# A change to a kernel

A Trainium2 kernel in raw Bass. Each change is traced through the code before it is run; then its result is given, and at the end why.

## The inputs

From the reference program:

~~~python
kernel_name = 'mk_xattn_seq_d1_seqx_r2_d9de99'
~~~

The reference program's inputs, by name, type and shape:

~~~text
x: float32 [16, 512, 1024]
ctx_2048: float32 [16, 512, 1024]
L0_xattn_theta_w: float32 [256, 512]
L0_xattn_theta_b: float32 [256]
L0_xattn_phi_w: float32 [256, 512]
L0_xattn_phi_b: float32 [256]
L0_xattn_g_w: float32 [256, 512]
L0_xattn_g_b: float32 [256]
L0_xattn_w_w: float32 [512, 256]
L0_xattn_w_b: float32 [512]
L0_xattn_bn_gamma: float32 [512]
L0_xattn_bn_beta: float32 [512]
L0_xattn_bn_mean: float32 [512]
L0_xattn_bn_var: float32 [512]
~~~

## The kernel

This version passes the check below. Parts that the changes do not touch are left out, as marked.

~~~python
from contextlib import ExitStack
import concourse.bass as bass
from concourse import mybir
F32 = mybir.dt.float32
F32R = mybir.dt.float32r
BF16 = mybir.dt.bfloat16
ALU = mybir.AluOpType
ACT = mybir.ActivationFunctionType
P = 128
EPS = 1e-5
def xattn_kernel(nc, x, ctx_in, theta_w, theta_b, phi_w, phi_b, g_w, g_b, w_w, w_b,
                 bn_gamma, bn_beta, bn_mean, bn_var, out):
    B, C, N = x.shape
    CI = theta_w.shape[0]
    KC = C // P
    KI = CI // P
    HALF = 512
    NH = N // HALF
    CH = N // P
    QT = 4
    QN = N // QT
    NK = C // 32
    RING = 4
    assert CH * 32 == QN and NH * HALF == N
    HELD = [(0, 0), (0, 1), (0, 2), (1, 1), (1, 2), (1, 3), (2, 2), (2, 3), (3, 0), (3, 3)]
    UPPER = len(HELD) * P
    BANK_SPAN = [(0, 3 * P), (3 * P, 6 * P), (6 * P, UPPER)]
    LOWER = [(3, 2), (0, 3), (1, 0), (2, 1), (3, 1), (2, 0)]
    TURNED_EARLY = [(0, 0, 0), (1, 1, 0), (2, 2, 0), (3, 1, 1), (4, 2, 1), (6, 2, 2), (8, 0, 3)]
    TURNED_LATE = [(5, 3, 1), (7, 3, 2), (9, 3, 3)]
    LAST_OF_BANK = (2, 5, 9)
    PLAIN = [(0, 3, 0), (3, 6, 5), (6, 9, 10), (9, 10, 15)]
    TURN_COLUMNS = [(0, 3), (0, 1), (0, 1, 2), (1, 2, 3)]
    TURN_FIRST = [0, 2, 4, 7]
    TURN_GROUPS = [(0, 7), (7, 10)]
    GRAM_COLUMNS = [slice(0, 3), slice(1, 4), slice(2, 4), slice(0, 4, 3)]
    GRAM_PLACES = [(0, 3), (3, 6), (6, 8), (8, 10)]
    GRAM_TURNED = [slice(0, 5, 2), slice(3, 8, 2), slice(6, 9, 2), slice(1, 10, 8)]
    ACT_MOVES = [(a, d) for a in (2, 3) for d in range(4) if a != d] + [(1, 0)]
    DVE_MOVES = [(a, d) for a in range(4) for d in range(4) if (a, d) not in ACT_MOVES]
    T_BANK = [0, 1, 2, 0]
    Q_BANK = [1, 2]
    T_ORDER = [2, 3, 1, 0]
    WARM_UP = 14
    NW = 5
    NO = KC * NH
    NT = KI * NH
    with ExitStack() as ctx:
        def sb(name, shape, dt=F32):
            return ctx.enter_context(nc.sbuf_tensor(name, shape, dt))
        def sem(name):
            return ctx.enter_context(nc.semaphore(name))
        x_sb = [sb(f"x_sb{p}", [P, KC, N]) for p in range(2)]
        ctx_sb = sb("ctx_sb", [P, NK, QN])
        ctxT = sb("ctxT", [P, RING, C])
# ... lines 56 to 62 left out
        gram_lo = sb("gram_lo", [P, UPPER], F32R)
        low_hi = sb("low_hi", [P, len(LOWER), P], F32R)
        low_lo = sb("low_lo", [P, len(LOWER), P], F32R)
        stage = sb("stage", [P, UPPER])
        mt = sb("mt", [P, KC, C], F32R)
# ... lines 68 to 72 left out
        wp_lo = sb("wp_lo", [P, KC, CI], F32R)
        z_hi = sb("z_hi", [P, KC, C], F32R)
        z_lo = sb("z_lo", [P, KC, C], F32R)
        phi_nat = sb("phi_nat", [P, KI, C])
        zb_row = sb("zb_row", [P, C])
        bp_row = sb("bp_row", [P, CI])
        ctx_sum = sb("ctx_sum", [P, C])
        fold = sb("fold", [P, C])
        sum_parts = sb("sum_parts", [P, C], F32R)
        ident = sb("ident", [P, P])
        ident_r = sb("ident_r", [P, P], F32R)
        ones_r = sb("ones_r", [P, P], F32R)
        junk = sb("junk", [P, KI, C], BF16)
        s_col = sb("s_col", [P, KC])
        p1_raw = sb("p1_raw", [P, KI])
        p1 = sb("p1", [P, KI])
        vec_rows = sb("vec_rows", [3 * KC + 3 * KI, P])
        vec_cols = sb("vec_cols", [P, 3 * KC + 3 * KI])
        bt_col, bp_col, bg_col = (vec_cols[:, 3 * KC + i * KI:3 * KC + (i + 1) * KI] for i in range(3))
        nbp_col = sb("nbp_col", [P, KI])
        tmp = sb("tmp", [P, 8, KC])
        const = sb("const", [P, KC])
        scale = sb("scale", [P, KC])
        def f(ap):
            return ap.bitcast(F32)
        m_flat = mt[:, :, :].rearrange("p a b -> p (a b)")
# ... lines 99 to 109 left out
        VECTORS = (w_b, bn_beta, bn_mean, theta_b, phi_b, g_b)
        def load_first_ctx(eng, parts, half):
            src = ctx_in[0].rearrange("(k q) (a n) -> a q k n", q=32, a=QT)
            cols = slice(half * (QN // 2), (half + 1) * (QN // 2))
            for a in parts:
                eng.dma_start(ctx_sb[32 * a:32 * a + 32, :, cols], src[a][:, :, cols]).then_inc(in_first[half], 16)
        def load_vectors(eng, which):
            for i in which:
                v = VECTORS[i]
                row = sum(u.shape[0] // P for u in VECTORS[:i])
                eng.dma_start(vec_rows[row:row + v.shape[0] // P, :],
                              v.rearrange("(m p) -> m p", p=P)).then_inc(in_vec, 16)
        def turned_ctx(b, c):
            return first_half[:, c - RING, :] if first(b) and c >= RING else ctxT[:, c % RING, :]
        gbank = [ctx.enter_context(nc.psum_tensor(f"gbank{i}", [P, HALF], F32)) for i in range(3)]
        wbank = [ctx.enter_context(nc.psum_tensor(f"wbank{i}", [P, HALF], F32)) for i in range(NW)]
        GRAM_BANK = [gbank[1], gbank[2], gbank[0], wbank[4]]
        FIRST_M_BANK = [wbank[4], wbank[1], wbank[2], wbank[0]]
        W_BANK = [wbank[3], wbank[4]]
        NORM_BANK = VEC_BANK = wbank[3]
        TP_BANK = [wbank[1], wbank[2], wbank[0], wbank[3]]
        S_BANK = wbank[3]
        Z_BANK = [wbank[1], wbank[2], wbank[4], wbank[0]]
        ZB_BANK = wbank[3]
        LOW_BANK = [wbank[4], wbank[0]]
        TH_BANK = [[wbank[1], wbank[2]], [wbank[4], wbank[0]]]
        LAST_PIECES = [(0, HALF, wbank[1]), (HALF, HALF // 2, wbank[2]), (HALF + HALF // 2, HALF // 2, wbank[3])]
        OUT_BANK = [[wbank[1], wbank[2]], [wbank[3], gbank[0]], [wbank[4], wbank[0]], [wbank[1], wbank[2]]]
        in_w1, in_w2, in_w3, in_vec, in_bp = (sem(n) for n in ("in_w1", "in_w2", "in_w3", "in_vec", "in_bp"))
        in_w4 = sem("in_w4")
        in_ctx = [sem(f"in_ctx{h}") for h in range(2)]
        in_x = [sem(f"in_x{p}") for p in range(2)]
        stored = sem("stored")
        ident_done, ones_done, ident_r_made = sem("ident_done"), sem("ones_done"), sem("ident_r_made")
        vec_step = sem("vec_step")
        vec_turned, vec_taken = sem("vec_turned"), sem("vec_taken")
# ... lines 146 to 151 left out
        w_scaled, wide_made = sem("w_scaled"), sem("wide_made")
        w_turned, w_taken = sem("w_turned"), sem("w_taken")
        tp_turned, tp_hi_made, tp_taken = sem("tp_turned"), sem("tp_hi_made"), sem("tp_taken")
        z_done, z_hi_made, z_taken = sem("z_done"), sem("z_hi_made"), sem("z_taken")
        ctxT_made = sem("ctxT_made")
        ctxT_hi_made = sem("ctxT_hi_made")
        ctxT_lo_made = sem("ctxT_lo_made")
        ctxT_used = sem("ctxT_used")
        sum_moved, sum_split, sum_packed = sem("sum_moved"), sem("sum_split"), sem("sum_packed")
        x_hi_made, x_lo_made = sem("x_hi_made"), sem("x_lo_made")
        gram_chunk = sem("gram_chunk")
        gram_row = sem("gram_row")
        m_done, m_made = sem("m_done"), sem("m_made")
        row_turned = sem("row_turned")
        moved_by_dve, moved_by_act = sem("moved_by_dve"), sem("moved_by_act")
        gram_f32 = sem("gram_f32")
        gram_hi_made, gram_lo_made = sem("gram_hi_made"), sem("gram_lo_made")
        low_done, low_hi_made, low_lo_made = (sem(n) for n in ("low_done", "low_hi_made", "low_lo_made"))
        s_done, s_made, s_taken = (sem(n) for n in ("s_done", "s_made", "s_taken"))
        th_done, th_hi_made, th_lo_made = (sem(n) for n in ("th_done", "th_hi_made", "th_lo_made"))
        t_done, t_taken, t_hi_made, t_lo_made = (sem(n) for n in ("t_done", "t_taken", "t_hi_made", "t_lo_made"))
# ... lines 173 to 175 left out
        def held(tile, j, i):
            at = HELD.index((j, i)) * P
            return tile[:, at:at + P]
        def gram_block(up, low, j, i):
            return held(up, j, i) if (j, i) in HELD else low[:, LOWER.index((j, i)), :]
        def gram_bank(place):
            i = min(place // 3, 2)
            at = place * P - BANK_SPAN[i][0]
            return gbank[i][:, at:at + P]
        def blocks(ap, j):
            if j < KC - 1:
                return ap[:, GRAM_COLUMNS[j].start * P:GRAM_COLUMNS[j].stop * P]
            return ap.rearrange("p (k q) -> p k q", q=P)[:, GRAM_COLUMNS[j], :]
        def move(eng_copy, g, a, d):
            lo, hi_ = TURN_GROUPS[g]
            return eng_copy(turned_home[32 * d:32 * d + 32, lo:hi_, 32 * a:32 * a + 32],
                            turned_here[32 * a:32 * a + 32, lo:hi_, 32 * d:32 * d + 32])
        def first(b):
            return isinstance(b, int) and b == 0
        def batches(eng, body):
            body(0, 0, 0, True, True)
            body(1, 0, 1, True, True)
            with eng.Fori(1, B // 2 - 1) as t:
                body(2 * t, t, 0, True, True)
                body(2 * t + 1, t, 1, True, True)
            body(B - 2, B // 2 - 1, 0, True, False)
            body(B - 1, B // 2 - 1, 1, False, False)
        block = ctx.enter_context(nc.Block())
        @block.sync
        def _(sp):
            def load_ctx(b, half):
                src = ctx_in[b].rearrange("(k q) (a n) -> a q k n", q=32, a=QT)
                cols = slice(half * (QN // 2), (half + 1) * (QN // 2))
                for a in range(QT):
                    sp.dma_start(ctx_sb[32 * a:32 * a + 32, :, cols], src[a][:, :, cols]).then_inc(in_ctx[half], 16)
            def load_x(b, par):
                sp.dma_start(x_sb[par][:, :, :], x[b].rearrange("(m p) n -> p m n", p=P)).then_inc(in_x[par], 16)
            sp.dma_start(norm_rows[KC:2 * KC, :], bn_var.rearrange("(m p) -> m p", p=P)).then_inc(in_norm, 16)
            load_first_ctx(sp, (0, 1), 0)
            load_first_ctx(sp, (0, 1), 1)
            load_vectors(sp, range(0, 3))
            sp.dma_start(w_nat, w_w.rearrange("(m p) c -> p m c", p=P)).then_inc(in_w1, 16)
            load_x(0, 0)
            sp.dma_start(theta_nat, theta_w.rearrange("(k p) c -> p k c", p=P)).then_inc(in_w4, 16)
            sp.dma_start(phi_nat[:, :, :], phi_w.rearrange("(k p) c -> p k c", p=P)).then_inc(in_w3, 16)
            sp.dma_start(g_nat, g_w.rearrange("(k p) c -> p k c", p=P)).then_inc(in_w2, 16)
            sp.dma_start(bp_row[:, :], phi_b.partition_broadcast(P)).then_inc(in_bp, 16)
            sp.wait_ge(ctxT_made, RING)
            load_ctx(1, 0)
            sp.wait_ge(ctxT_made, CH)
            load_ctx(1, 1)
            sp.wait_ge(zb_done, 1)
            sp.wait_ge(first_lo, CH)
            sp.wait_ge(ctxT_used, CH)
            load_x(1, 1)
            def body(b, half, par, nxt, nxt2):
                if nxt2:
                    sp.wait_ge(ctxT_made, CH * b + (CH + RING))
                    load_ctx(b + 2, 0)
                    sp.wait_ge(ctxT_made, CH * b + 2 * CH)
                    load_ctx(b + 2, 1)
                for m in range(KC if nxt else KC - 1):
                    sp.wait_ge(work_free, NO * b + NH * (m + 1))
                    sp.dma_start(out[b].rearrange("(m p) n -> m p n", p=P)[m], x_sb[par][:, m, :]).then_inc(stored, 16)
                if not nxt:
                    m = KC - 1
                    for i, (a, n, bank) in enumerate(LAST_PIECES):
                        sp.wait_ge(work_free, NO * b + (NH * m + i + 1))
                        sp.dma_start(out[b].rearrange("(m p) n -> p m n", p=P)[:, m, a:a + n],
                                     x_sb[par][:, m, a:a + n]).then_inc(stored, 16)
                if nxt2:
                    sp.wait_ge(stored, b * (16 * KC) + 16 * KC)
                    load_x(b + 2, par)
            batches(sp, body)
            sp.wait_ge(stored, 16 * (KC * B - 1 + len(LAST_PIECES)))
        @block.gpsimd
        def _(pool):
            nc.gpsimd.memset(ident[:, :], 0.0).then_inc(ident_done, 1)
            pool.wait_ge(ident_done, 1)
            nc.gpsimd.affine_select(out=ident[:, :], in_=ident[:, :], compare_op=ALU.not_equal, fill=1.0, base=0,
                                    pattern=[[-1, P]], channel_multiplier=1).then_inc(ident_done, 1)
            nc.gpsimd.memset(ones_r[:, :].bitcast(F32), 1.0).then_inc(ones_done, 1)
            nc.gpsimd.memset(x_hi[:, 0, 0:HALF].bitcast(F32), 1.0).then_inc(ones_done, 1)
            def lo_part(b, c, sem_):
                nc.gpsimd.tensor_tensor(ctxT_lo[:, c, :], turned_ctx(b, c), f(ctxT_hi[:, c, :]),
                                        ALU.subtract).then_inc(sem_, 1)
            def sum_up(b, c):
                src = turned_ctx(b, c)
                if c == 0:
                    nc.gpsimd.tensor_copy(ctx_sum[:, :], src).then_inc(ctxT_used, 1)
                else:
                    pool.wait_ge(ctxT_used, CH * b + c)
                    nc.gpsimd.tensor_tensor(ctx_sum[:, :], ctx_sum[:, :], src, ALU.add).then_inc(ctxT_used, 1)
            def sum_rest(b):
                pool.wait_ge(ctxT_used, CH * b + CH)
                pool.wait_ge(sum_moved, b + 1)
                up = slice(0, P // 2)
                nc.gpsimd.tensor_tensor(sum_parts[up, :], ctx_sum[up, :], fold[up, :], ALU.add).then_inc(sum_split, 1)
                nc.gpsimd.tensor_tensor(ctx_sum[up, :], ctx_sum[up, :], fold[up, :], ALU.add).then_inc(sum_split, 1)
                pool.wait_ge(sum_split, 3 * b + 2)
                nc.gpsimd.tensor_tensor(fold[up, :], ctx_sum[up, :], f(sum_parts[up, :]),
                                        ALU.subtract).then_inc(sum_split, 1)
            def prep_ctx(b):
                pool.wait_ge(sum_split, 3 * b)
                for c in range(CH):
                    pool.wait_ge(ctxT_hi_made, CH * b + (c + 1))
                    lo_part(b, c, ctxT_lo_made)
                    sum_up(b, c)
            def prep_x(b, par):
                for k in range(KC):
                    pool.wait_ge(x_hi_made, KC * b + (k + 1))
                    nc.gpsimd.tensor_tensor(x_lo[:, k, :], x_sb[par][:, k, :], f(x_hi[:, k, :]),
                                            ALU.subtract).then_inc(x_lo_made, 1)
            for c in range(CH):
                pool.wait_ge(ctxT_hi_made, c + 1)
                lo_part(0, c, first_lo)
            for c in range(CH):
                sum_up(0, c)
            for k in (2, 3):
                pool.wait_ge(x_hi_made, k + 1)
                nc.gpsimd.tensor_tensor(x_lo[:, k, :], x_sb[0][:, k, :], f(x_hi[:, k, :]),
                                        ALU.subtract).then_inc(first_x_lo_pool, 1)
            sum_rest(0)
            def body(b, half, par, nxt, nxt2):
                if nxt:
                    prep_ctx(b + 1)
                    prep_x(b + 1, 1 - par)
                    sum_rest(b + 1)
            batches(pool, body)
        @block.scalar
        def _(act):
            def hi(dst, src, sem_):
                nc.scalar.activation(dst, src, ACT.Copy).then_inc(sem_, 1)
            def ctx_hi(b, c):
                act.wait_ge(ctxT_made, CH * b + (c + 1))
                hi(ctxT_hi[:, c, :], turned_ctx(b, c), ctxT_hi_made)
            def prep_x(b, half, par):
                act.wait_ge(in_x[par], 16 * half + 16)
                for k in range(KC):
                    hi(x_hi[:, k, :], x_sb[par][:, k, :], x_hi_made)
            def move_sum(b):
                act.wait_ge(ctxT_used, CH * b + CH)
                nc.scalar.activation(fold[0:P // 2, :], ctx_sum[P // 2:P, :], ACT.Copy).then_inc(sum_moved, 1)
            def pack_sum(b):
                act.wait_ge(sum_split, 3 * b + 3)
                hi(sum_parts[P // 2:P, :], fold[0:P // 2, :], sum_packed)
            act.dma_start(norm_rows[0:KC, :], bn_gamma.rearrange("(m p) -> m p", p=P)).then_inc(in_norm, 16)
            load_first_ctx(act, (2, 3), 0)
            act.wait_ge(ident_done, 2)
            nc.scalar.activation(tmp[:, 7, :], ident[:, 0:KC], ACT.Sqrt)
            load_first_ctx(act, (2, 3), 1)
            act.wait_ge(vec_step, 1)
            nc.scalar.activation(tmp[:, 1, :], tmp[:, 0, :], ACT.Sqrt).then_inc(root_done, 1)
            load_vectors(act, range(3, 6))
            hi(ident_r[:, :], ident[:, :], ident_r_made)
            for c in range(CH):
                ctx_hi(0, c)
            act.wait_ge(scale_made, 1)
            act.wait_ge(in_w1, 16)
            for m in range(KC):
                nc.scalar.activation(w_nat[:, m, :], w_nat[:, m, :], ACT.Identity,
                                     scale=scale[:, m:m + 1]).then_inc(w_scaled, 1)
            act.wait_ge(ones_done, 1)
            act.wait_ge(vec_taken, 1)
            for k in range(KI):
                nc.scalar.activation(bg_wide[:, k, :], f(ones_r[:, :]), ACT.Identity,
                                     scale=bg_col[:, k:k + 1]).then_inc(wide_made, 1)
            def first_x_hi(k):
                hi(x_hi[:, k, :], x_sb[0][:, k, :], x_hi_made)
            def first_gram_hi(i):
                a, z = BANK_SPAN[i]
                act.wait_ge(gram_f32, i + 1)
                hi(gram_hi[:, a:z], stage[:, a:z], gram_hi_made)
            def z_hi_part(j):
                act.wait_ge(z_done, j + 1)
                hi(z_hi[:, j, :], Z_BANK[j][:, :], z_hi_made)
            act.wait_ge(in_x[0], 16)
            first_x_hi(0)
            first_x_hi(1)
            for i in range(KC):
                act.wait_ge(m_done, min(i + 1, KC - 1))
                if i == KC - 1:
                    act.wait_ge(gram_chunk, CH)
                hi(mt[:, i, :], FIRST_M_BANK[i][:, :], m_made)
            for g, dst in enumerate((wt_hi[:, 0:2, :], wt_hi[:, 2:4, :], wp_hi[:, 0:2, :], wp_hi[:, 2:4, :])):
                act.wait_ge(tp_turned, g + 1)
                hi(dst, TP_BANK[g][:, :].rearrange("p (k c) -> p k c", k=2), tp_hi_made)
            first_x_hi(2)
            first_gram_hi(0)
            first_gram_hi(1)
            z_hi_part(0)
            first_gram_hi(2)
            first_x_hi(3)
            for j in range(1, KC):
                z_hi_part(j)
            move_sum(0)
            def body(b, half, par, nxt, nxt2):
                def next_hi(c):
                    if nxt:
                        act.wait_ge(gram_chunk, CH * b + (c + 1))
                        ctx_hi(b + 1, c)
                def move_turned():
                    def copy(dst, src):
                        return nc.scalar.activation(dst, src, ACT.Copy)
                    for g in range(len(TURN_GROUPS)):
                        act.wait_ge(row_turned, KC * b + ((3, 4)[g] - KC))
                        for a, d in ACT_MOVES:
                            move(copy, g, a, d).then_inc(moved_by_act, 1)
                def gram_hi_part(i):
                    a, z = BANK_SPAN[i]
                    act.wait_ge(gram_f32, 3 * b + (i + 1))
                    hi(gram_hi[:, a:z], stage[:, a:z], gram_hi_made)
                if not first(b):
                    move_turned()
                    pack_sum(b)
                    gram_hi_part(0)
                    gram_hi_part(1)
                    gram_hi_part(2)
                    next_hi(0)
                    next_hi(1)
                    next_hi(2)
                for g in range(2):
                    act.wait_ge(low_done, 2 * b + (g + 1))
                    hi(low_hi[:, 3 * g:3 * g + 3, :],
                       LOW_BANK[g][:, 0:3 * P].rearrange("p (j c) -> p j c", j=3), low_hi_made)
                if first(b):
                    pack_sum(b)
                def theta(m):
                    for h in range(NH):
                        act.wait_ge(th_done, NT * b + (NH * m + h + 1))
                        nc.scalar.activation(th_hi[:, m, h * HALF:(h + 1) * HALF], TH_BANK[m][h][:, :],
                                             ACT.Identity, bias=bt_col[:, m:m + 1]).then_inc(th_hi_made, 1)
                if not first(b):
                    next_hi(3)
                theta(0)
                if first(b):
                    for c in range(RING):
                        next_hi(c)
                else:
                    next_hi(4)
                    next_hi(5)
                for r, m in enumerate(T_ORDER):
                    act.wait_ge(t_taken, KC * b + (r + 1))
                    hi(t_hi[:, m, :], stage[:, r * CI:(r + 1) * CI], t_hi_made)
                if first(b):
                    next_hi(4)
                    next_hi(5)
                else:
                    next_hi(6)
                    next_hi(7)
                for k in range(KI):
                    act.wait_ge(q_taken, KI * b + (k + 1))
                    hi(q_hi[:, k, :], gbank[Q_BANK[k]][:, :], q_hi_made)
                theta(1)
                if first(b):
                    next_hi(6)
                    next_hi(7)
                if nxt:
                    prep_x(b + 1, half + (1 if par else 0), 1 - par)
                    move_sum(b + 1)
            batches(act, body)
        @block.vector
        def _(dve):
            steps = [0]
            def chain(ins):
                steps[0] += 1
                ins.then_inc(vec_step, 1)
                dve.wait_ge(vec_step, steps[0])
            def transpose_chunk(b, c):
                if not first(b):
                    if isinstance(b, int) and b == 1 and c < RING:
                        dve.wait_ge(ctxT_used, c + 1)
                    else:
                        dve.wait_ge(ctxT_used, CH * b + (c + 1 - RING))
                nc.vector.transpose(turned_ctx(b, c).rearrange("p (k q) -> p k q", q=32),
                                    ctx_sb[:, :, 32 * c:32 * c + 32]).then_inc(ctxT_made, 1)
            wb_, beta_, mean_ = (vec_cols[:, i * KC:(i + 1) * KC] for i in range(3))
            gamma_, var_ = NORM_BANK[:, 0:KC], NORM_BANK[:, KC:2 * KC]
            ve, root, r0, r2, r3, r4, wm = (tmp[:, i, :] for i in range(7))
            dve.wait_ge(norm_turned, 1)
            chain(nc.vector.tensor_scalar(ve, var_, EPS, None, ALU.add))
            dve.wait_ge(root_done, 1)
            chain(nc.vector.reciprocal(r0, root))
            chain(nc.vector.tensor_tensor(r2, r0, r0, ALU.mult))
            chain(nc.vector.tensor_tensor(r3, r2, ve, ALU.mult))
            chain(nc.vector.tensor_scalar(r4, r3, -0.5, 1.5, ALU.mult, ALU.add))
            chain(nc.vector.tensor_tensor(r2, r0, r4, ALU.mult))
            chain(nc.vector.tensor_tensor(r0, r2, gamma_, ALU.mult))
            nc.vector.tensor_scalar(scale[:, :], r0, 1.0 / N, None, ALU.mult).then_inc(scale_made, 1)
            for h in range(2):
                dve.wait_ge(in_first[h], 16 * QT)
                for c in range(RING):
                    transpose_chunk(0, h * RING + c)
            dve.wait_ge(vec_turned, 1)
            nc.vector.tensor_copy(vec_cols[:, :], VEC_BANK[:, 0:3 * KC + 3 * KI]).then_inc(vec_taken, 1)
            def gram_sum(b, i):
                a, z, m = PLAIN[i]
                g = min(i, 2)
                if i < 3:
                    dve.wait_ge(gram_row, 3 * b + (i + 1))
                at = a * P - BANK_SPAN[g][0]
                ins = nc.vector.tensor_tensor(stage[:, a * P:z * P], gbank[g][:, at:at + (z - a) * P],
                                              f(m_flat[:, m * P:(m + z - a) * P]), ALU.add)
                if i != 2:
                    ins.then_inc(gram_f32, 1)
# ... lines 481 to 494 left out
                def move_group(g):
                    dve.wait_ge(row_turned, KC * b + ((3, 4)[g] - KC))
                    for a, d in DVE_MOVES:
                        move(nc.vector.tensor_copy, g, a, d).then_inc(moved_by_dve, 1)
# ... lines 499 to 503 left out
            def gram_row_sum(b, j):
                if j == 0:
                    dve.wait_ge(moved_by_dve, 2 * len(DVE_MOVES) * b)
                    dve.wait_ge(moved_by_act, 2 * len(ACT_MOVES) * b)
                if j < KC - 1:
                    dve.wait_ge(gram_row, 3 * b + (j + 1))
# ... lines 510 to 517 left out
            def gram_lo_part(b, i):
                a, z = BANK_SPAN[i]
                dve.wait_ge(gram_hi_made, 3 * b + (i + 1))
                nc.vector.tensor_tensor(gram_lo[:, a:z], stage[:, a:z], f(gram_hi[:, a:z]),
                                        ALU.subtract).then_inc(gram_lo_made, 1)
            def first_x_lo_part(k):
                dve.wait_ge(x_hi_made, k + 1)
                nc.vector.tensor_tensor(x_lo[:, k, :], x_sb[0][:, k, :], f(x_hi[:, k, :]),
                                        ALU.subtract).then_inc(first_x_lo, 1)
            def z_lo_part(j):
                dve.wait_ge(z_hi_made, j + 1)
                nc.vector.tensor_tensor(z_lo[:, j, :], Z_BANK[j][:, :], f(z_hi[:, j, :]),
                                        ALU.subtract).then_inc(z_taken, 1)
            first_x_lo_part(0)
            first_x_lo_part(1)
# ... lines 533 to 535 left out
            for g, (dh, dl) in enumerate(((wt_hi[:, 0:2, :], wt_lo[:, 0:2, :]), (wt_hi[:, 2:4, :], wt_lo[:, 2:4, :]),
                                          (wp_hi[:, 0:2, :], wp_lo[:, 0:2, :]), (wp_hi[:, 2:4, :], wp_lo[:, 2:4, :]))):
                dve.wait_ge(tp_hi_made, g + 1)
                nc.vector.tensor_tensor(dl, TP_BANK[g][:, :].rearrange("p (k c) -> p k c", k=2), f(dh),
                                        ALU.subtract).then_inc(tp_taken, 1)
            for i in range(len(PLAIN)):
                gram_sum(0, i)
# ... lines 543 to 549 left out
            gram_lo_part(0, 2)
            def body(b, half, par, nxt, nxt2):
                def next_ctx():
                    dve.wait_ge(in_ctx[0], b * (16 * QT) + 16 * QT)
                    for c in range(RING):
                        transpose_chunk(b + 1, c)
# ... lines 556 to 563 left out
                for g in range(2):
                    dve.wait_ge(low_hi_made, 2 * b + (g + 1))
                    nc.vector.tensor_tensor(low_lo[:, 3 * g:3 * g + 3, :],
                                            LOW_BANK[g][:, 0:3 * P].rearrange("p (j c) -> p j c", j=3),
                                            f(low_hi[:, 3 * g:3 * g + 3, :]),
                                            ALU.subtract).then_inc(low_lo_made, 1)
                def theta(m):
                    for h in range(NH):
                        dve.wait_ge(th_hi_made, NT * b + (NH * m + h + 1))
                        cols = slice(h * HALF, (h + 1) * HALF)
                        nc.vector.scalar_tensor_tensor(out=th_lo[:, m, cols], in0=TH_BANK[m][h][:, :],
                                                       scalar=bt_col[:, m:m + 1], in1=f(th_hi[:, m, cols]),
                                                       op0=ALU.add, op1=ALU.subtract).then_inc(th_lo_made, 1)
                def columns_of_s():
                    dve.wait_ge(s_done, b + 1)
                    for i in range(KC):
                        nc.vector.tensor_tensor_reduce(junk[:, 0, i * P:(i + 1) * P], S_BANK[:, i * P:(i + 1) * P], ident[:, :], 1.0, 0.0,
                                                       ALU.mult, ALU.add, s_col[:, i:i + 1]).then_inc(s_made, 1)
                if first(b):
                    dve.wait_ge(in_bp, 16)
# ... lines 584 to 587 left out
                if nxt and not first(b):
                    dve.wait_ge(in_ctx[1], b * (16 * QT) + 16 * QT)
                    transpose_chunk(b + 1, 4)
                    transpose_chunk(b + 1, 5)
# ... lines 592 to 594 left out
                def t_lo_part(r):
                    m = T_ORDER[r]
                    dve.wait_ge(t_hi_made, KC * b + (r + 1))
                    nc.vector.tensor_tensor(t_lo[:, m, :], stage[:, r * CI:(r + 1) * CI], f(t_hi[:, m, :]),
                                            ALU.subtract).then_inc(t_lo_made, 1)
                for r, m in enumerate(T_ORDER):
                    dve.wait_ge(t_done, KC * b + (r + 1))
                    nc.vector.scalar_tensor_tensor(out=stage[:, r * CI:(r + 1) * CI], in0=bp_row[:, :],
                                                   scalar=s_col[:, m:m + 1],
                                                   in1=gbank[T_BANK[r]][:, 0:CI],
                                                   op0=ALU.mult, op1=ALU.add).then_inc(t_taken, 1)
                    if r > 0:
                        t_lo_part(r - 1)
# ... lines 608 to 610 left out
                for k in range(KI):
                    nc.vector.tensor_tensor_reduce(junk[:, k, :], S_BANK[:, :], phi_nat[:, k, :], 1.0, 0.0,
                                                   ALU.mult, ALU.add, p1_raw[:, k:k + 1]).then_inc(s_made, 1)
                dve.wait_ge(s_made, 6 * b + 6)
                nc.vector.tensor_tensor(p1[:, :], p1_raw[:, :], nbp_col[:, :], ALU.add).then_inc(s_taken, 1)
                if first(b):
                    dve.wait_ge(vec_taken, 1)
                    chain(nc.vector.tensor_tensor(wm, wb_, mean_, ALU.subtract))
                    chain(nc.vector.tensor_tensor(r3, wm, r0, ALU.mult))
                    chain(nc.vector.tensor_tensor(const[:, :], r3, beta_, ALU.add))
                    dve.wait_ge(in_ctx[1], b * (16 * QT) + 16 * QT)
                    transpose_chunk(b + 1, 4)
                    transpose_chunk(b + 1, 5)
# ... lines 624 to 626 left out
                def q_lo_part(k):
                    dve.wait_ge(q_hi_made, KI * b + (k + 1))
                    nc.vector.tensor_tensor(q_lo[:, k, :], gbank[Q_BANK[k]][:, :], f(q_hi[:, k, :]),
                                            ALU.subtract).then_inc(q_lo_made, 1)
                dve.wait_ge(s_taken, b + 1)
                for k in range(KI):
                    dve.wait_ge(q_done, KI * b + (k + 1))
                    nc.vector.scalar_tensor_tensor(out=gbank[Q_BANK[k]][:, :], in0=zb_row[:, :],
                                                   scalar=p1[:, k:k + 1], in1=gbank[Q_BANK[k]][:, :],
                                                   op0=ALU.mult, op1=ALU.add).then_inc(q_taken, 1)
                    if k > 0:
                        q_lo_part(k - 1)
# ... lines 639 to 643 left out
                def last_row(m):
                    for i, (a, n, bank) in enumerate(LAST_PIECES):
                        dve.wait_ge(out_done, NO * b + (NH * m + i + 1))
                        nc.vector.scalar_tensor_tensor(out=x_sb[par][:, m, a:a + n], in0=bank[:, 0:n],
                                                       scalar=const[:, m:m + 1], in1=x_sb[par][:, m, a:a + n],
                                                       op0=ALU.add, op1=ALU.add).then_inc(work_free, 1)
                for m in range(KC):
                    if m == KC - 1 and not nxt:
                        last_row(m)
                        break
                    for h in range(NH):
                        cols = slice(h * HALF, (h + 1) * HALF)
                        dve.wait_ge(out_done, NO * b + (NH * m + h + 1))
                        nc.vector.scalar_tensor_tensor(out=x_sb[par][:, m, cols], in0=OUT_BANK[m][h][:, :],
                                                       scalar=const[:, m:m + 1], in1=x_sb[par][:, m, cols],
                                                       op0=ALU.add, op1=ALU.add).then_inc(work_free, 1)
            batches(dve, body)
        @block.tensor
        def _(pe):
            def mm(dst, lhsT, rhs, start, stop):
                return nc.tensor.matmul(dst, lhsT, rhs, start=start, stop=stop, skip_group_check=True)
            def turn_norm():
                pe.wait_ge(ident_done, 2)
                pe.wait_ge(in_norm, 16 * 2)
                nc.tensor.transpose(NORM_BANK[:, 0:2 * KC], norm_rows, ident[0:2 * KC, 0:2 * KC]).then_inc(norm_turned, 1)
            def turn_vectors():
                pe.wait_ge(in_vec, 16 * len(VECTORS))
                pe.wait_ge(vec_step, 7)
                rows = 3 * KC + 3 * KI
                nc.tensor.transpose(VEC_BANK[:, 0:rows], vec_rows[:, :], ident[0:rows, 0:rows]).then_inc(vec_turned, 1)
            def turn_theta_phi():
                for g in range(4):
# ... lines 676 to 687 left out
            def turn_w():
                pe.wait_ge(w_scaled, KC)
                for k in range(KI):
                    if k == 0:
                        pe.wait_ge(vec_taken, 1)
                    else:
                        pe.wait_ge(m_made, 1)
                    for m in range(KC):
                        ins = nc.tensor.transpose(W_BANK[k][:, m * P:(m + 1) * P], w_nat[:, m, k * P:(k + 1) * P],
                                                  ident[:, :])
                    ins.then_inc(w_turned, 1)
# ... lines 699 to 718 left out
            def body(b, half, par, nxt, nxt2):
                def hi_of(c, i):
                    return ctxT_hi[:, c, i * P:(i + 1) * P]
                def s_chunk(c):
                    pe.wait_ge(ctxT_hi_made, CH * b + (c + 1))
                    mm(gbank[0][:, 0:3 * P], hi_of(c, 0), ctxT_hi[:, c, 0:3 * P], c == 0, False)
                    mm(gbank[1][:, 0:3 * P], hi_of(c, 1), ctxT_hi[:, c, P:4 * P], c == 0, False)
                    mm(gbank[2][:, 0:2 * P], hi_of(c, 2), ctxT_hi[:, c, 2 * P:4 * P], c == 0, False)
                    mm(gbank[2][:, 2 * P:4 * P], hi_of(c, 3),
                       ctxT_hi[:, c, :].rearrange("p (k q) -> p k q", q=P)[:, 0::3, :], False, False)
# ... lines 729 to 740 left out
                else:
                    for i in range(KC):
                        if i >= 2:
                            pe.wait_ge(work_free, NO * b + ((4, 5)[i - 2] - NO))
                        for c in range(CH):
                            if i == 0:
                                pe.wait_ge(ctxT_hi_made, CH * b + (c + 1))
                                pe.wait_ge(ctxT_lo_made, CH * b + (c + 1 - CH))
                            ins = mm(GRAM_BANK[i][:, :], hi_of(c, i), ctxT_lo[:, c, :], c == 0, False)
                        ins.then_inc(m_done, 1)
                    for j in range(KC):
                        pe.wait_ge(row_turned, KC * b + (j + 1 - KC))
                        for c in range(CH):
                            ins = mm(blocks(GRAM_BANK[j][:, :], j), hi_of(c, j), blocks(ctxT_hi[:, c, :], j), False,
                                     c == CH - 1)
                            if j == KC - 1:
                                ins.then_inc(gram_chunk, 1)
                        if j < KC - 1:
                            ins.then_inc(gram_row, 1)
                def column_sums():
                    pe.wait_ge(sum_packed, b + 1)
                    mm(S_BANK[:, :], ones_r[:, :], sum_parts[:, :], True, True).then_inc(s_done, 1)
                if first(b):
                    turn_w()
                    turn_theta_phi()
                def turned(blocks):
                    for place, j, i in blocks:
                        ins = mm(gram_bank(place), mt[:, j, i * P:(i + 1) * P], ident_r[:, :], False,
                                 place in LAST_OF_BANK)
                        if place in LAST_OF_BANK:
                            ins.then_inc(gram_row, 1)
                if first(b):
                    pe.wait_ge(m_made, 3)
                    turned(TURNED_EARLY)
                    pe.wait_ge(m_made, 4)
                    turned(TURNED_LATE)
                def theta(m, ks):
                    for k in ks:
                        if k == 0 and m == 0 and first(b):
                            pe.wait_ge(tp_taken, 4)
                            pe.wait_ge(z_taken, 2)
                        elif k == 0 and m == 0:
                            pe.wait_ge(work_free, NO * b)
                        if k == 0 and m == 1:
                            pe.wait_ge(low_lo_made, 2 * b + 2)
                        if m == 0 and first(b) and k < 2:
                            pe.wait_ge(first_x_lo, k + 1)
                        elif m == 0 and first(b):
                            pe.wait_ge(first_x_lo_pool, k - 1)
                        elif m == 0:
                            pe.wait_ge(x_lo_made, KC * b + (k + 1 - KC))
                        w_h, w_l = wt_hi[:, k, m * P:(m + 1) * P], wt_lo[:, k, m * P:(m + 1) * P]
                        for w, src in ((w_h, x_hi), (w_h, x_lo), (w_l, x_hi)):
                            for h in range(NH):
                                last = k == KC - 1 and w is w_l
                                ins = mm(TH_BANK[m][h][:, :], w, src[:, k, h * HALF:(h + 1) * HALF],
                                         k == 0 and src is x_hi and w is w_h, last)
                                if last:
                                    ins.then_inc(th_done, 1)
                def t_block(r):
                    m = T_ORDER[r]
                    dst = gbank[T_BANK[r]][:, 0:CI]
                    for j in range(KC):
                        g_h, g_l = gram_block(gram_hi, low_hi, j, m), gram_block(gram_lo, low_lo, j, m)
                        mm(dst, g_h, wp_hi[:, j, :], j == 0, False)
                        mm(dst, g_h, wp_lo[:, j, :], False, False)
                        ins = mm(dst, g_l, wp_hi[:, j, :], False, j == KC - 1)
                    ins.then_inc(t_done, 1)
# ... lines 809 to 847 left out
                def out_part(m, k):
                    q_h, q_l = q_hi[:, k, m * P:(m + 1) * P], q_lo[:, k, m * P:(m + 1) * P]
                    for w, src in ((q_h, th_hi), (q_h, th_lo), (q_l, th_hi)):
                        for h in range(NH):
                            last = k == KI - 1 and w is q_l
                            ins = mm(OUT_BANK[m][h][:, :], w, src[:, k, h * HALF:(h + 1) * HALF],
                                     k == 0 and src is th_hi and w is q_h, last)
                            if last:
                                ins.then_inc(out_done, 1)
                def last_row(m):
                    for a, n, bank in LAST_PIECES:
                        if bank is OUT_BANK[1][0]:
                            pe.wait_ge(work_free, NO * b + (NH + 1))
                        for k in range(KI):
                            q_h, q_l = q_hi[:, k, m * P:(m + 1) * P], q_lo[:, k, m * P:(m + 1) * P]
                            mm(bank[:, 0:n], q_h, th_hi[:, k, a:a + n], k == 0, False)
                            mm(bank[:, 0:n], q_h, th_lo[:, k, a:a + n], False, False)
                            ins = mm(bank[:, 0:n], q_l, th_hi[:, k, a:a + n], False, k == KI - 1)
                        ins.then_inc(out_done, 1)
# ... lines 867 to 885 left out
_INS = ['x', 'ctx_2048', 'L0_xattn_theta_w', 'L0_xattn_theta_b', 'L0_xattn_phi_w', 'L0_xattn_phi_b',
        'L0_xattn_g_w', 'L0_xattn_g_b', 'L0_xattn_w_w', 'L0_xattn_w_b', 'L0_xattn_bn_gamma',
        'L0_xattn_bn_beta', 'L0_xattn_bn_mean', 'L0_xattn_bn_var']
_OUT = ((16, 512, 1024), 'float32')
def kernel(**inputs):
# ... lines 891 to 896 left out
    for name in _INS:
        a = _np.ascontiguousarray(inputs[name])
        arrays[f"in_{name}_dram"] = a
        args.append(nc.dram_tensor(f"in_{name}_dram", a.shape, _mybir.dt.from_np(a.dtype), kind="ExternalInput").ap())
    shape, dtype = _OUT
    args.append(nc.dram_tensor("out_0_dram", shape, _mybir.dt.from_np(_np.dtype(dtype)), kind="ExternalOutput").ap())
# ... lines 903 to 906 left out
~~~

## The check

Each version is built for the chip and then run in the instruction-level simulator with its race detector on. The run must end, and the outputs must be finite and agree with the reference within bounds. A version can fail by a data race, a semaphore race, a deadlock, NaN or inf, wrong values, a read of memory that it has not written, or a refusal by the build. The simulator fills memory that was never written with NaN and refuses most reads of bytes that still belong to an earlier tile.

## Change 1, to the kernel above

~~~diff
--- before.py
+++ after.py
@@ -79,6 +79,10 @@
         ctx_sum = sb("ctx_sum", [P, C])
         fold = sb("fold", [P, C])
         sum_parts = sb("sum_parts", [P, C], F32R)
+        quarter_sum = sb("quarter_sum", [P, NK])
+        half_sum = sb("half_sum", [P, NK])
+        packed_sum = sb("packed_sum", [P, NK], F32R)
+        ident_32 = sb("ident_32", [P, 32])
         ident = sb("ident", [P, P])
         ident_r = sb("ident_r", [P, P], F32R)
         ones_r = sb("ones_r", [P, P], F32R)
@@ -86,7 +90,7 @@
         s_col = sb("s_col", [P, KC])
         p1_raw = sb("p1_raw", [P, KI])
         p1 = sb("p1", [P, KI])
-        vec_rows = sb("vec_rows", [3 * KC + 3 * KI, P])
+        vec_rows = fold[0:3 * KC + 3 * KI, 0:P]
         vec_cols = sb("vec_cols", [P, 3 * KC + 3 * KI])
         bt_col, bp_col, bg_col = (vec_cols[:, 3 * KC + i * KI:3 * KC + (i + 1) * KI] for i in range(3))
         nbp_col = sb("nbp_col", [P, KI])
@@ -158,6 +162,7 @@
         ctxT_lo_made = sem("ctxT_lo_made")
         ctxT_used = sem("ctxT_used")
         sum_moved, sum_split, sum_packed = sem("sum_moved"), sem("sum_split"), sem("sum_packed")
+        ident_32_made, ctx_summed, sum_spread = sem("ident_32_made"), sem("ctx_summed"), sem("sum_spread")
         x_hi_made, x_lo_made = sem("x_hi_made"), sem("x_lo_made")
         gram_chunk = sem("gram_chunk")
         gram_row = sem("gram_row")
@@ -230,6 +235,7 @@
             load_x(1, 1)
             def body(b, half, par, nxt, nxt2):
                 if nxt2:
+                    sp.wait_ge(ctx_summed, NK * b + NK)
                     sp.wait_ge(ctxT_made, CH * b + (CH + RING))
                     load_ctx(b + 2, 0)
                     sp.wait_ge(ctxT_made, CH * b + 2 * CH)
@@ -259,28 +265,50 @@
             def lo_part(b, c, sem_):
                 nc.gpsimd.tensor_tensor(ctxT_lo[:, c, :], turned_ctx(b, c), f(ctxT_hi[:, c, :]),
                                         ALU.subtract).then_inc(sem_, 1)
-            def sum_up(b, c):
-                src = turned_ctx(b, c)
+            pool.wait_ge(ident_done, 2)
+            for i in range(3):
+                if i > 0:
+                    pool.wait_ge(ident_32_made, i)
+                nc.gpsimd.tensor_tensor(ident_32[:, :], ident[:, 0:32] if i == 0 else ident_32[:, :],
+                                        ident[:, 32 * i + 32:32 * i + 64], ALU.add).then_inc(ident_32_made, 1)
+            pool.wait_ge(ident_32_made, 3)
+            def first_sum_up(c):
+                src = turned_ctx(0, c)
                 if c == 0:
                     nc.gpsimd.tensor_copy(ctx_sum[:, :], src).then_inc(ctxT_used, 1)
                 else:
-                    pool.wait_ge(ctxT_used, CH * b + c)
+                    pool.wait_ge(ctxT_used, c)
                     nc.gpsimd.tensor_tensor(ctx_sum[:, :], ctx_sum[:, :], src, ALU.add).then_inc(ctxT_used, 1)
-            def sum_rest(b):
-                pool.wait_ge(ctxT_used, CH * b + CH)
-                pool.wait_ge(sum_moved, b + 1)
+            def first_sum_rest():
+                pool.wait_ge(ctxT_used, CH)
+                pool.wait_ge(sum_moved, 1)
                 up = slice(0, P // 2)
                 nc.gpsimd.tensor_tensor(sum_parts[up, :], ctx_sum[up, :], fold[up, :], ALU.add).then_inc(sum_split, 1)
                 nc.gpsimd.tensor_tensor(ctx_sum[up, :], ctx_sum[up, :], fold[up, :], ALU.add).then_inc(sum_split, 1)
-                pool.wait_ge(sum_split, 3 * b + 2)
+                pool.wait_ge(sum_split, 2)
                 nc.gpsimd.tensor_tensor(fold[up, :], ctx_sum[up, :], f(sum_parts[up, :]),
                                         ALU.subtract).then_inc(sum_split, 1)
+            def split_sum(b):
+                up = slice(0, P // 2)
+                pool.wait_ge(sum_moved, b + 1)
+                nc.gpsimd.tensor_tensor(packed_sum[up, :], quarter_sum[up, :], half_sum[up, :],
+                                        ALU.add).then_inc(sum_split, 1)
+                nc.gpsimd.tensor_tensor(half_sum[up, :], quarter_sum[up, :], half_sum[up, :],
+                                        ALU.add).then_inc(sum_split, 1)
+                pool.wait_ge(sum_split, 3 * b + 2)
+                nc.gpsimd.tensor_tensor(half_sum[up, :], half_sum[up, :], f(packed_sum[up, :]),
+                                        ALU.subtract).then_inc(sum_split, 1)
+            def spread_sum(b):
+                pool.wait_ge(s_done, b)
+                pool.wait_ge(sum_packed, b + 1)
+                nc.gpsimd.tensor_tensor(sum_parts[:, :].rearrange("p (k q) -> p k q", q=32),
+                                        ident_32[:, :].rearrange("p (o q) -> p o q", o=1).broadcast_to([P, NK, 32]),
+                                        f(packed_sum[:, :]).rearrange("p (k o) -> p k o", o=1).broadcast_to([P, NK, 32]),
+                                        ALU.mult).then_inc(sum_spread, 1)
             def prep_ctx(b):
-                pool.wait_ge(sum_split, 3 * b)
                 for c in range(CH):
                     pool.wait_ge(ctxT_hi_made, CH * b + (c + 1))
                     lo_part(b, c, ctxT_lo_made)
-                    sum_up(b, c)
             def prep_x(b, par):
                 for k in range(KC):
                     pool.wait_ge(x_hi_made, KC * b + (k + 1))
@@ -290,17 +318,18 @@
                 pool.wait_ge(ctxT_hi_made, c + 1)
                 lo_part(0, c, first_lo)
             for c in range(CH):
-                sum_up(0, c)
+                first_sum_up(c)
             for k in (2, 3):
                 pool.wait_ge(x_hi_made, k + 1)
                 nc.gpsimd.tensor_tensor(x_lo[:, k, :], x_sb[0][:, k, :], f(x_hi[:, k, :]),
                                         ALU.subtract).then_inc(first_x_lo_pool, 1)
-            sum_rest(0)
+            first_sum_rest()
             def body(b, half, par, nxt, nxt2):
                 if nxt:
                     prep_ctx(b + 1)
+                    split_sum(b + 1)
                     prep_x(b + 1, 1 - par)
-                    sum_rest(b + 1)
+                    spread_sum(b + 1)
             batches(pool, body)
         @block.scalar
         def _(act):
@@ -313,11 +342,28 @@
                 act.wait_ge(in_x[par], 16 * half + 16)
                 for k in range(KC):
                     hi(x_hi[:, k, :], x_sb[par][:, k, :], x_hi_made)
+            SUM_ROOMS = [t[:, h * QN:(h + 1) * QN] for t in (ctx_sum, fold) for h in range(2)]
+            def sum_ctx(b, half, rooms):
+                for h in range(2):
+                    act.wait_ge(in_ctx[h], b * (16 * QT))
+                if half == 0:
+                    act.wait_ge(sum_split, 3 * b)
+                for k in range(half * (NK // 2), (half + 1) * (NK // 2)):
+                    if len(rooms) < NK // 2:
+                        act.wait_ge(ctx_summed, NK * b + (k + 1 - NK - len(rooms)))
+                    nc.scalar.activation(rooms[k % len(rooms)], ctx_sb[:, k, :], ACT.Copy,
+                                         accum_out=quarter_sum[:, k:k + 1]).then_inc(ctx_summed, 1)
             def move_sum(b):
-                act.wait_ge(ctxT_used, CH * b + CH)
-                nc.scalar.activation(fold[0:P // 2, :], ctx_sum[P // 2:P, :], ACT.Copy).then_inc(sum_moved, 1)
+                act.wait_ge(ctx_summed, NK * b)
+                nc.scalar.activation(half_sum[0:P // 2, :], quarter_sum[P // 2:P, :], ACT.Copy).then_inc(sum_moved, 1)
             def pack_sum(b):
                 act.wait_ge(sum_split, 3 * b + 3)
+                hi(packed_sum[P // 2:P, :], half_sum[0:P // 2, :], sum_packed)
+            def first_move_sum():
+                act.wait_ge(ctxT_used, CH)
+                nc.scalar.activation(fold[0:P // 2, :], ctx_sum[P // 2:P, :], ACT.Copy).then_inc(sum_moved, 1)
+            def first_pack_sum():
+                act.wait_ge(sum_split, 3)
                 hi(sum_parts[P // 2:P, :], fold[0:P // 2, :], sum_packed)
             act.dma_start(norm_rows[0:KC, :], bn_gamma.rearrange("(m p) -> m p", p=P)).then_inc(in_norm, 16)
             load_first_ctx(act, (2, 3), 0)
@@ -368,7 +414,9 @@
             first_x_hi(3)
             for j in range(1, KC):
                 z_hi_part(j)
-            move_sum(0)
+            first_move_sum()
+            act.wait_ge(ctxT_used, RING)
+            sum_ctx(1, 0, [ctxT[:, c, h * QN:(h + 1) * QN] for c in range(RING) for h in range(2)])
             def body(b, half, par, nxt, nxt2):
                 def next_hi(c):
                     if nxt:
@@ -387,7 +435,6 @@
                     hi(gram_hi[:, a:z], stage[:, a:z], gram_hi_made)
                 if not first(b):
                     move_turned()
-                    pack_sum(b)
                     gram_hi_part(0)
                     gram_hi_part(1)
                     gram_hi_part(2)
@@ -399,7 +446,7 @@
                     hi(low_hi[:, 3 * g:3 * g + 3, :],
                        LOW_BANK[g][:, 0:3 * P].rearrange("p (j c) -> p j c", j=3), low_hi_made)
                 if first(b):
-                    pack_sum(b)
+                    first_pack_sum()
                 def theta(m):
                     for h in range(NH):
                         act.wait_ge(th_done, NT * b + (NH * m + h + 1))
@@ -417,6 +464,9 @@
                 for r, m in enumerate(T_ORDER):
                     act.wait_ge(t_taken, KC * b + (r + 1))
                     hi(t_hi[:, m, :], stage[:, r * CI:(r + 1) * CI], t_hi_made)
+                if nxt:
+                    sum_ctx(b + 1, 1, SUM_ROOMS)
+                    move_sum(b + 1)
                 if first(b):
                     next_hi(4)
                     next_hi(5)
@@ -432,7 +482,9 @@
                     next_hi(7)
                 if nxt:
                     prep_x(b + 1, half + (1 if par else 0), 1 - par)
-                    move_sum(b + 1)
+                    pack_sum(b + 1)
+                if nxt2:
+                    sum_ctx(b + 2, 0, SUM_ROOMS)
             batches(act, body)
         @block.vector
         def _(dve):
@@ -445,8 +497,10 @@
                 if not first(b):
                     if isinstance(b, int) and b == 1 and c < RING:
                         dve.wait_ge(ctxT_used, c + 1)
+                        if c == 0:
+                            dve.wait_ge(ctx_summed, NK // 2)
                     else:
-                        dve.wait_ge(ctxT_used, CH * b + (c + 1 - RING))
+                        dve.wait_ge(ctxT_lo_made, CH * b + (c + 1 - RING - CH))
                 nc.vector.transpose(turned_ctx(b, c).rearrange("p (k q) -> p k q", q=32),
                                     ctx_sb[:, :, 32 * c:32 * c + 32]).then_inc(ctxT_made, 1)
             wb_, beta_, mean_ = (vec_cols[:, i * KC:(i + 1) * KC] for i in range(3))
@@ -758,7 +812,10 @@
                         if j < KC - 1:
                             ins.then_inc(gram_row, 1)
                 def column_sums():
-                    pe.wait_ge(sum_packed, b + 1)
+                    if first(b):
+                        pe.wait_ge(sum_packed, 1)
+                    else:
+                        pe.wait_ge(sum_spread, b)
                     mm(S_BANK[:, :], ones_r[:, :], sum_parts[:, :], True, True).then_inc(s_done, 1)
                 if first(b):
                     turn_w()
~~~

### Trace

1. Hunks in order.
 - New SBUF `quarter_sum`, `half_sum`, `packed_sum` (F32R), all [128,16], and `ident_32` [128,32].
 - `vec_rows` becomes `fold[0:18, 0:128]`.
 - New semaphores `ident_32_made`, `ctx_summed`, `sum_spread`.
 - SP waits on `ctx_summed` before reloading `ctx_sb`.
 - Pool builds `ident_32`, keeps the old summing for batch 0 only, and gains `split_sum` and `spread_sum`; `prep_ctx` loses `sum_up` and a `sum_split` wait.
 - ACT gains `sum_ctx` (accumulating copies of `ctx_sb` dumped into `ctxT`, `ctx_sum`, `fold`), with `move_sum`/`pack_sum` moved.
 - DVE's ring wait changes from `ctxT_used` to `ctxT_lo_made`.
 - PE's `column_sums` waits `sum_spread`.

2. Constants: B=16, C=512, N=1024, so KC=4, QN=256, CH=8, NK=16, RING=4. `3*KC+3*KI` is 18 with CI=256. Space: 64+64+64+128 bytes are added and the 512-byte `vec_rows` goes, so per-partition use falls.

3. Is the new sum the same number? `ctx_sb[32a+q, k, n]` holds channel 32k+q at position 256a+n. `accum_out` over 256 columns gives `quarter_sum[32a+q, k]`. `move_sum` brings partitions 64–127 down, and `split_sum` adds them, giving a rounded part in `packed_sum[0:64]` and the remainder in `half_sum`. `pack_sum` puts the remainder in `packed_sum[64:128]`. `ident_32` is the sum of four 32-column slices of `ident`: 1 where p mod 32 = q. `spread_sum` gives `sum_parts[p, 32k+q] = ident_32[p,q]*packed_sum[p,k]`. The ones matmul over p then adds two high and two low pieces per channel, which is the whole sum. The product with 0 or 1 keeps the F32R value. The values agree.

4. Does `vec_rows` in `fold` collide? Six DMAs write it, PE reads it in `turn_vectors`, DVE follows with `vec_taken`. The first printed later write of `fold` is ACT's `first_move_sum`, behind `act.wait_ge(vec_taken, 1)`. That orders it. Whether an unprinted alias shares `fold` is not visible.

5. `ident_32` on Pool: trip 0 reads `ident` after `wait_ge(ident_done, 2)`; trips 1 and 2 wait 1 and 2 on `ident_32_made`; then a wait for 3. Every read follows a completed write.

6. First `sum_ctx(1, 0, ...)`. It waits `in_ctx[0/1] >= 64`, `sum_split >= 3`, `ctxT_used >= 4`. Eight rooms in `ctxT` slots 0–3 receive dumps. Could Pool still be reading those slots? All eight `first_lo` operations precede the sums in Pool's queue. The Trainium skill's GPSIMD page says an instruction completes only when all eight cores have finished, and each core takes instructions in order, so `ctxT_used` 4 covers them. ACT's own `ctx_hi(0,c)` reads are covered by the same wait, since Pool had waited `ctxT_hi_made` for each chunk before its `first_lo` operations. DVE writes the slots for batch 1 only after `ctx_summed >= NK // 2`, that is 8, at c=0. No overlap remains.

7. `SUM_ROOMS`: four rooms, wait `16b + k+1-16-4`. Batch 1, k=8: 5; k=12: 9, which is exactly k=8 done. Batch 2, k=0: 13, covering batch 1's k=12. Batch 15, k=15: 236. The previous owners of `ctx_sum` and `fold` finish with `sum_split` 3 and ACT's `first_pack_sum`, which precedes `sum_ctx(1,1)` on ACT, with `t_taken` waits between. Safe.

8. `quarter_sum` reuse: `sum_ctx(b,0)` waits `sum_split >= 3b`. Batch 0 gives 3 and each batch gives 3 more, so batch b-1 ends at 3b: Pool's reads are over. `move_sum(b)` waits `ctx_summed >= 16b`, all sixteen columns. `split_sum(b)` waits `sum_moved >= b+1`, exactly batch b. `half_sum` is rewritten by ACT only after its own `pack_sum(b-1)`, which had waited `sum_split >= 3b`.

9. `packed_sum[64:128]`: ACT's `pack_sum(b)` overwrites what `spread_sum(b-1)` read. For b=2: `spread_sum(1)` feeds `sum_spread` 1, PE's column sums, `s_done` 2, DVE's `s_col`, and `t_taken`, which ACT awaits in body(1) ahead of `pack_sum(2)`. The chain orders it. `sum_parts` is rewritten after `s_done >= b`, so PE's batch b-1 read is complete, and `sum_packed >= b+1` guards the read of both halves.

10. DVE ring: `8b + c+1-4-8`. Batch 1, c=4: 1 (chunk 0's lo). Batch 2, c=0: 5 (batch 1's chunk 4). Batch 15, c=7: 116 = 112+4, chunk 3 of batch 15. Lo waits for hi of the same chunk, so ACT's read is covered too. The count starts at batch 1 because batch 0 uses `first_lo`; the offset -CH matches. For `ctxT_hi`, ACT's overwrite follows `ctxT_made`, which follows the older lo reads.

11. `ctx_sb` reuse: SP body(b) waits `ctx_summed >= 16(b+1)`, all of batch b+1, then the transposes by `ctxT_made`. Those sums waited for both `in_ctx` halves, so no later DMA increment can satisfy an earlier wait.

12. Deadlock, body(0): ACT sums half 1 of batch 1 after `t_hi`, giving 16, and SP loads batch 2 once `ctxT_made` reaches 12 and 16. ACT's hi of chunks 4–7 and Pool's lo do not need batch 2. At its end ACT waits `in_ctx >= 128` for `sum_ctx(2,0)`, already enabled by its own earlier count. Middle b: SP must first finish body(b-1): its stores need only `work_free` of b-1, then `load_x(b+1)`. Nothing there waits on ACT's end of body(b). Pool: `split_sum(b+1)` precedes `prep_x`, so `pack_sum(b+1)` placed after ACT's `prep_x` is not circular; `spread_sum(b+1)` then waits `s_done >= b+1`, PE's current batch. Last trips: body(13) sums half 0 of batch 15, body(14) half 1, and body(15) has neither. No cycle shows.

13. Operands: Pool's broadcasts are step-0 later dims, with dim 0 still partitions; no PSUM is touched. ACT's accumulator output is described by the Trainium skill's ScalarE page as available with the same operands for any function. Whether it restarts at each instruction that page does not say outright; it describes the sum as along the free dim.

14. Left out in part: body, gram_row_sum, kernel, make_z, turn_row, turn_rows, turn_theta_phi; an alias there onto `fold` or `ctx_sum` cannot be excluded. The riskiest new access is ACT dumping into live `ctxT` slots, closed by `act.wait_ge(ctxT_used, RING)` on one side and `dve.wait_ge(ctx_summed, NK // 2)` on the other. No fault was found, so the version is expected to pass.

Verdict before the run: it passes the check (chance of passing: 80 in 100).

### Result

The version passed the check. It also gave the right result on a Trainium2 chip.

## Why change 1 passed

A near version failed with a data race:

~~~text
RaceCondition: Single-core race (core 0)
READ(ident) without proper synchronization with prior op WRITE(ident) which is Pool instruction #7, but this READ is only synchronized with Pool instructions through #5.
Prior Instruction I-344 :  PL TensorScalarAffineSelect out=[dt.float32@ident_set:[[128, 128], [1, 128]]] in=[R[Pool_val_1065353216_345], dt.float32@ident_set:[[128, 128], [1, 128]]] base=0 pattern=[[-1, 128]] channel_multiplier=1 compare_op=AluOpType.not_equal fill_value=nan  update:S[ident_done]++1
[cut]
~~~

From that version to this one (the hunks that bear on the fault; 6 others are left out):

~~~diff
--- before.py
+++ after.py
@@ -266,4 +266,5 @@
                 nc.gpsimd.tensor_tensor(ctxT_lo[:, c, :], turned_ctx(b, c), f(ctxT_hi[:, c, :]),
                                         ALU.subtract).then_inc(sem_, 1)
+            pool.wait_ge(ident_done, 2)
             for i in range(3):
                 if i > 0:
~~~

The change adds a Pool read of `ident` on the queue that has just written it. `affine_select` fills `ident` and makes the second `ident_done` increment; Pool itself had waited only `pool.wait_ge(ident_done, 1)`, for the memset. In this version `pool.wait_ge(ident_done, 2)` stands before the first add into `ident_32`.

The near version lacks that line. Its message reports a READ of `ident` synchronized with Pool only through #5, while the WRITE, I-344, is #7 and updates `ident_done`. The reader's own line is cut; it is likely the first `ident_32` add, since the printed reads on PE and ACT that come soon after wait for 2. The deciding rule comes from the message: queue order does not count as synchronization here, so a Pool read of what an earlier Pool instruction wrote needs a wait that covers that write, or an explicit drain. Harm on a chip from the near version was not run.

Change 1 also gives the accumulating copies several rooms. Batch 1 at k=12 waits `ctx_summed` 9, exactly the k=8 dump that used that room.

The trace in hindsight. The forecast was right. Step 5 decided it: it took the new reads of `ident` and `ident_32` and closed them with the waits at 2, 1, 2 and 3. Step 7's values 5, 9, 13 and 236 recount correctly, as do step 10's 1, 5 and 116. Step 14 ranked the `ctxT` dumps as riskiest, while the near version broke first on `ident`. Step 13 left open whether the accumulator restarts at each instruction, and step 14 whether an unprinted alias lies on `fold`; the simulator pass and the right chip result settle the first for this kernel, and for the second show only that such an alias, if there is one, brought no reported race and no wrong result.

To carry over. When a change adds a Pool read of a buffer that an earlier Pool instruction writes, check that a wait on Pool itself, or an explicit drain, covers that last writer, and that Pool does not merely wait for an earlier increment on the same semaphore.
